# Reordering the first round's max units: prologue order, pair-and-quarter numbering, context splits and the fp16 identity copy

A Trainium2 kernel in raw Bass, reviewed for correctness before it was run.

## The reference

~~~python
import numpy as np
import jax
import jax.numpy as jnp
def _softmax(x, axis=-1):
    return jax.nn.softmax(x, axis=axis)
def _gelu(x):
    return jax.nn.gelu(x, approximate=True)
def _silu(x):
    return jax.nn.silu(x)
def _sigmoid(x):
    return jax.nn.sigmoid(x)
def _layernorm(x, axis=-1, eps=1e-05):
    m = jnp.mean(x, axis=axis, keepdims=True)
    v = jnp.var(x, axis=axis, keepdims=True)
    return (x - m) / jnp.sqrt(v + eps)
def _scatter_add(tgt, idx, src, axis=0):
    return tgt.at[idx].add(src)
def _segment_sum(src, seg, n):
    return jax.ops.segment_sum(src, seg, n)
kernel_name = 'mk_perceiver_d2_seqx_r4_1e10bf'
def setup_inputs(seed: int=0):
    np.random.seed(seed)
    _w = jnp.asarray
    def _rec_inputs():
        import jax
        import jax.numpy as jnp
        _rk = jax.random.key(seed)
        x = -0.0002928 + 1 * jax.random.normal(jax.random.fold_in(_rk, 1), (8, 64, 256), jnp.float32)
        _lenS = 64 - jax.random.randint(jax.random.fold_in(_rk, 7), (8,), 0, max(1, 64 // 4) + 1, jnp.int32)
        _lenS2 = 1601 - jax.random.randint(jax.random.fold_in(_rk, 8), (8,), 0, max(1, 1601 // 4) + 1, jnp.int32)
        _ctx_1024P = jax.random.normal(jax.random.fold_in(_rk, 11), (8, 16, 256), jnp.float32)
        _ctx_1024c = jax.random.dirichlet(jax.random.fold_in(_rk, 511), 0.3 * jnp.ones((16,), jnp.float32), (8, 1601))
        _ctx_1024t = jnp.einsum('bsk,bkd->bsd', _ctx_1024c, _ctx_1024P)
        _ctx_1024t = _ctx_1024t * jax.lax.rsqrt(jnp.mean(jnp.square(_ctx_1024t)) + 1e-12) * 0.953939
        ctx_1024 = -1.39393e-06 + 0.999914 * (_ctx_1024t + 0.3 * jax.random.normal(jax.random.fold_in(_rk, 611), (8, 1601, 256), jnp.float32))
        return (x, ctx_1024)
    x, ctx_1024 = _rec_inputs()
    def _L0_xattn_setup():
        import jax, jax.numpy as jnp
        import numpy as np
        D_MODEL = 256
        NUM_HEADS = 16
        HEAD_DIM = D_MODEL // NUM_HEADS
        BATCH = 2
        SEQ = 512
        def _split_heads(x):
            b, s, d = x.shape
            return x.reshape(b, s, NUM_HEADS, HEAD_DIM).transpose(0, 2, 1, 3)
        key = jax.random.key(seed)
        ks = jax.random.split(key, 7)
        s = 1.0 / np.sqrt(D_MODEL)
        return {'q': jax.random.normal(ks[0], (BATCH, SEQ, D_MODEL), jnp.float32), 'k': jax.random.normal(ks[1], (BATCH, SEQ, D_MODEL), jnp.float32), 'v': jax.random.normal(ks[2], (BATCH, SEQ, D_MODEL), jnp.float32), 'Wq': jax.random.normal(ks[3], (D_MODEL, D_MODEL), jnp.float32) * s, 'Wk': jax.random.normal(ks[4], (D_MODEL, D_MODEL), jnp.float32) * s, 'Wv': jax.random.normal(ks[5], (D_MODEL, D_MODEL), jnp.float32) * s, 'Wo': jax.random.normal(ks[6], (D_MODEL, D_MODEL), jnp.float32) * s}
    _L0_xattn_all = _L0_xattn_setup()
    _L0_xattn_in = {k: v for k, v in _L0_xattn_all.items() if k in ('Wq', 'Wk', 'Wv', 'Wo')}
    del _L0_xattn_all
    def _L0_attn_setup():
        import jax, jax.numpy as jnp
        import numpy as np
        HID = 256
        HEADS = 16
        HEAD_DIM = HID // HEADS
        key = jax.random.key(seed)
        ks = jax.random.split(key, 6)
        N, S = (4, 1024)
        scale = 1.0 / np.sqrt(HID)
        return {'x': jax.random.normal(ks[0], (N, S, HID), dtype=jnp.float32), 'Wq': jax.random.normal(ks[1], (HID, HID), dtype=jnp.float32) * scale, 'Wk': jax.random.normal(ks[2], (HID, HID), dtype=jnp.float32) * scale, 'Wv': jax.random.normal(ks[3], (HID, HID), dtype=jnp.float32) * scale, 'Wo': jax.random.normal(ks[4], (HID, HID), dtype=jnp.float32) * scale, 'bo': jnp.zeros((HID,), dtype=jnp.float32)}
    _L0_attn_all = _L0_attn_setup()
    _L0_attn_in = {k: v for k, v in _L0_attn_all.items() if k in ('Wq', 'Wk', 'Wv', 'Wo', 'bo')}
    del _L0_attn_all
    def _L0_ffn_setup():
        import jax, jax.numpy as jnp
        import numpy as np
        B, S, D, E = (4, 1024, 256, 8)
        key = jax.random.key(seed)
        k1, k2, k3, k4, k5 = jax.random.split(key, 5)
        scale = 1.0 / np.sqrt(D)
        return {'x': jax.random.normal(k1, (B, S, D), dtype=jnp.float32), 'Wg': jax.random.normal(k2, (D, D), dtype=jnp.float32) * scale, 'bg': jnp.zeros((D,), dtype=jnp.float32), 'We': jax.random.normal(k3, (E, D, D), dtype=jnp.float32) * scale, 'be': jnp.zeros((E, D), dtype=jnp.float32)}
    _L0_ffn_all = _L0_ffn_setup()
    _L0_ffn_in = {k: v for k, v in _L0_ffn_all.items() if k in ('Wg', 'bg', 'We', 'be')}
    del _L0_ffn_all
    def _L1_xattn_setup():
        import jax, jax.numpy as jnp
        import numpy as np
        D_MODEL = 256
        NUM_HEADS = 16
        D_K = D_MODEL // NUM_HEADS
        def _split_heads(x):
            B, S, _ = x.shape
            return x.reshape(B, S, NUM_HEADS, D_K).transpose(0, 2, 1, 3)
        key = jax.random.key(seed)
        ks = jax.random.split(key, 11)
        B, S = (2, 512)
        s = 1.0 / np.sqrt(D_MODEL)
        return {'Q': jax.random.normal(ks[0], (B, S, D_MODEL), jnp.float32), 'K': jax.random.normal(ks[1], (B, S, D_MODEL), jnp.float32), 'V': jax.random.normal(ks[2], (B, S, D_MODEL), jnp.float32), 'Wq': jax.random.normal(ks[3], (D_MODEL, D_MODEL), jnp.float32) * s, 'bq': jax.random.normal(ks[4], (D_MODEL,), jnp.float32) * s, 'Wk': jax.random.normal(ks[5], (D_MODEL, D_MODEL), jnp.float32) * s, 'bk': jax.random.normal(ks[6], (D_MODEL,), jnp.float32) * s, 'Wv': jax.random.normal(ks[7], (D_MODEL, D_MODEL), jnp.float32) * s, 'bv': jax.random.normal(ks[8], (D_MODEL,), jnp.float32) * s, 'Wo': jax.random.normal(ks[9], (D_MODEL, D_MODEL), jnp.float32) * s, 'bo': jax.random.normal(ks[10], (D_MODEL,), jnp.float32) * s}
    _L1_xattn_all = _L1_xattn_setup()
    _L1_xattn_in = {k: v for k, v in _L1_xattn_all.items() if k in ('Wq', 'bq', 'Wk', 'bk', 'Wv', 'bv', 'Wo', 'bo')}
    del _L1_xattn_all
    def _L1_attn_setup():
        import jax, jax.numpy as jnp
        import numpy as np
        LN_EPS = 1e-05
        CLAMP = 1000000.0
        key = jax.random.key(seed)
        k0, k1, k2, k3 = jax.random.split(key, 4)
        Bsz, L, D, N = (8, 512, 256, 64)
        x = jax.random.normal(k0, (Bsz, L, D), dtype=jnp.float32)
        A = jax.random.normal(k1, (N, N), dtype=jnp.float32) * 0.01
        B = jax.random.normal(k2, (N, D), dtype=jnp.float32) * 0.01
        C = jax.random.normal(k3, (D, N), dtype=jnp.float32) * 0.01
        gamma = jnp.ones((D,), dtype=jnp.float32)
        beta = jnp.zeros((D,), dtype=jnp.float32)
        return {'x': x, 'A': A, 'B': B, 'C': C, 'gamma': gamma, 'beta': beta}
    _L1_attn_all = _L1_attn_setup()
    _L1_attn_in = {k: v for k, v in _L1_attn_all.items() if k in ('A', 'B', 'C', 'gamma', 'beta')}
    del _L1_attn_all
    def _L1_ffn_setup():
        import jax, jax.numpy as jnp
        import numpy as np
        H = 256
        I = 1024
        E = 8
        K = 2
        B, S = (2, 512)
        def _moe_linear(x, router_w, expert_w):
            n_exp = router_w.shape[0]
            logits = x @ router_w.T
            vals, idx = jax.lax.top_k(logits, K)
            probs = jax.nn.softmax(vals, axis=-1)
            onehot = jax.nn.one_hot(idx, n_exp, dtype=x.dtype)
            combine = jnp.einsum('tk,tke->te', probs, onehot)
            out = jnp.zeros((x.shape[0], expert_w.shape[1]), x.dtype)
            for e in range(n_exp):
                out = out + combine[:, e:e + 1] * (x @ expert_w[e].T)
            return out
        key = jax.random.key(seed)
        ks = jax.random.split(key, 7)
        init = lambda k, shape, fan_in: jax.random.normal(k, shape, jnp.float32) / np.float32(np.sqrt(fan_in))
        return {'x': jax.random.normal(ks[0], (B, S, H), jnp.float32), 'router_gate': init(ks[1], (E, H), H), 'w_gate': init(ks[2], (E, I, H), H), 'router_up': init(ks[3], (E, H), H), 'w_up': init(ks[4], (E, I, H), H), 'router_down': init(ks[5], (E, I), I), 'w_down': init(ks[6], (E, H, I), I)}
    _L1_ffn_all = _L1_ffn_setup()
    _L1_ffn_in = {k: v for k, v in _L1_ffn_all.items() if k in ('router_gate', 'w_gate', 'router_up', 'w_up', 'router_down', 'w_down')}
    del _L1_ffn_all
    return {'x': x, 'ctx_1024': ctx_1024, 'L0_xattn_Wq': _L0_xattn_in['Wq'], 'L0_xattn_Wk': _L0_xattn_in['Wk'], 'L0_xattn_Wv': _L0_xattn_in['Wv'], 'L0_xattn_Wo': _L0_xattn_in['Wo'], 'L0_attn_Wq': _L0_attn_in['Wq'], 'L0_attn_Wk': _L0_attn_in['Wk'], 'L0_attn_Wv': _L0_attn_in['Wv'], 'L0_attn_Wo': _L0_attn_in['Wo'], 'L0_attn_bo': _L0_attn_in['bo'], 'L0_ffn_Wg': _L0_ffn_in['Wg'], 'L0_ffn_bg': _L0_ffn_in['bg'], 'L0_ffn_We': _L0_ffn_in['We'], 'L0_ffn_be': _L0_ffn_in['be'], 'L1_xattn_Wq': _L1_xattn_in['Wq'], 'L1_xattn_bq': _L1_xattn_in['bq'], 'L1_xattn_Wk': _L1_xattn_in['Wk'], 'L1_xattn_bk': _L1_xattn_in['bk'], 'L1_xattn_Wv': _L1_xattn_in['Wv'], 'L1_xattn_bv': _L1_xattn_in['bv'], 'L1_xattn_Wo': _L1_xattn_in['Wo'], 'L1_xattn_bo': _L1_xattn_in['bo'], 'L1_attn_A': _L1_attn_in['A'], 'L1_attn_B': _L1_attn_in['B'], 'L1_attn_C': _L1_attn_in['C'], 'L1_attn_gamma': _L1_attn_in['gamma'], 'L1_attn_beta': _L1_attn_in['beta'], 'L1_ffn_router_gate': _L1_ffn_in['router_gate'], 'L1_ffn_w_gate': _L1_ffn_in['w_gate'], 'L1_ffn_router_up': _L1_ffn_in['router_up'], 'L1_ffn_w_up': _L1_ffn_in['w_up'], 'L1_ffn_router_down': _L1_ffn_in['router_down'], 'L1_ffn_w_down': _L1_ffn_in['w_down']}
def reference(x, ctx_1024, L0_xattn_Wq, L0_xattn_Wk, L0_xattn_Wv, L0_xattn_Wo, L0_attn_Wq, L0_attn_Wk, L0_attn_Wv, L0_attn_Wo, L0_attn_bo, L0_ffn_Wg, L0_ffn_bg, L0_ffn_We, L0_ffn_be, L1_xattn_Wq, L1_xattn_bq, L1_xattn_Wk, L1_xattn_bk, L1_xattn_Wv, L1_xattn_bv, L1_xattn_Wo, L1_xattn_bo, L1_attn_A, L1_attn_B, L1_attn_C, L1_attn_gamma, L1_attn_beta, L1_ffn_router_gate, L1_ffn_w_gate, L1_ffn_router_up, L1_ffn_w_up, L1_ffn_router_down, L1_ffn_w_down):
    import jax
    import jax.numpy as jnp
    def _L0_xattn_ref(q, k, v, Wq, Wk, Wv, Wo):
        import jax, jax.numpy as jnp
        import numpy as np
        D_MODEL = 256
        NUM_HEADS = 16
        HEAD_DIM = D_MODEL // NUM_HEADS
        BATCH = 2
        SEQ = 512
        def _split_heads(x):
            b, s, d = x.shape
            return x.reshape(b, s, NUM_HEADS, HEAD_DIM).transpose(0, 2, 1, 3)
        qh = _split_heads(q @ Wq.T)
        kh = _split_heads(k @ Wk.T)
        vh = _split_heads(v @ Wv.T)
        scale = 1.0 / jnp.sqrt(jnp.asarray(HEAD_DIM, qh.dtype))
        scores = jnp.einsum('bhqd,bhkd->bhqk', qh, kh) * scale
        attn = jax.nn.softmax(scores, axis=-1)
        out = jnp.einsum('bhqk,bhkd->bhqd', attn, vh)
        out = out.transpose(0, 2, 1, 3).reshape(q.shape[0], q.shape[1], D_MODEL)
        return out @ Wo.T
    def _L0_attn_ref(x, Wq, Wk, Wv, Wo, bo):
        import jax, jax.numpy as jnp
        import numpy as np
        HID = 256
        HEADS = 16
        HEAD_DIM = HID // HEADS
        N, S, _ = x.shape
        q = (x @ Wq).reshape(N, S, HEADS, HEAD_DIM)
        k = (x @ Wk).reshape(N, S, HEADS, HEAD_DIM)
        v = (x @ Wv).reshape(N, S, HEADS, HEAD_DIM)
        q = jnp.swapaxes(q, 1, 2)
        k = jnp.swapaxes(k, 1, 2)
        v = jnp.swapaxes(v, 1, 2)
        energy = jnp.einsum('nahd,nbhd->nab', q, k)
        attention = jax.nn.softmax(energy / np.sqrt(HEAD_DIM), axis=2)
        out = jnp.einsum('nab,nbsd->nasd', attention, v)
        out = out.reshape(N, S, HID)
        return out @ Wo + bo
    def _L0_ffn_ref(x, Wg, bg, We, be):
        import jax, jax.numpy as jnp
        import numpy as np
        B, S, D, E = (4, 1024, 256, 8)
        probs = jax.nn.softmax(x @ Wg + bg, axis=-1)
        idx = jnp.argmax(probs, axis=-1)
        p = jnp.take_along_axis(probs, idx[..., None], axis=-1)[..., 0]
        e_idx = idx % We.shape[0]
        h = jax.nn.relu(jnp.einsum('bsd,edf->besf', x, We) + be[None, :, None, :])
        onehot = jax.nn.one_hot(e_idx, We.shape[0], dtype=x.dtype)
        out = jnp.einsum('besf,bse->bsf', h, onehot) * p[..., None]
        return out
    def _L1_xattn_ref(Q, K, V, Wq, bq, Wk, bk, Wv, bv, Wo, bo):
        import jax, jax.numpy as jnp
        import numpy as np
        D_MODEL = 256
        NUM_HEADS = 16
        D_K = D_MODEL // NUM_HEADS
        def _split_heads(x):
            B, S, _ = x.shape
            return x.reshape(B, S, NUM_HEADS, D_K).transpose(0, 2, 1, 3)
        q = _split_heads(Q @ Wq.T + bq)
        k = _split_heads(K @ Wk.T + bk)
        v = _split_heads(V @ Wv.T + bv)
        scale = 1.0 / jnp.sqrt(jnp.asarray(D_K, q.dtype))
        scores = jnp.einsum('bhqd,bhkd->bhqk', q, k) * scale
        attn = jax.nn.softmax(scores, axis=-1)
        out = jnp.einsum('bhqk,bhkd->bhqd', attn, v)
        B, H, S, dk = out.shape
        out = out.transpose(0, 2, 1, 3).reshape(B, S, H * dk)
        return out @ Wo.T + bo
    def _L1_attn_ref(x, A, B, C, gamma, beta):
        import jax, jax.numpy as jnp
        import numpy as np
        LN_EPS = 1e-05
        CLAMP = 1000000.0
        Bsz = x.shape[0]
        N = A.shape[0]
        uB = jnp.einsum('bld,nd->lbn', x, B)
        def step(state, u_t):
            s = state @ A.T + u_t
            return (s, s)
        init = jnp.zeros((Bsz, N), dtype=x.dtype)
        _, states = jax.lax.scan(step, init, uB)
        y = jnp.einsum('lbn,dn->bld', states, C)
        act = jax.nn.gelu(y, approximate=False)
        mean = jnp.mean(act, axis=-1, keepdims=True)
        var = jnp.var(act, axis=-1, keepdims=True)
        norm = (act - mean) / jnp.sqrt(var + LN_EPS) * gamma + beta
        return jnp.nan_to_num(norm, nan=0.0, posinf=CLAMP, neginf=-CLAMP)
    def _L1_ffn_ref(x, router_gate, w_gate, router_up, w_up, router_down, w_down):
        import jax, jax.numpy as jnp
        import numpy as np
        H = 256
        I = 1024
        E = 8
        K = 2
        B, S = (2, 512)
        def _moe_linear(x, router_w, expert_w):
            n_exp = router_w.shape[0]
            logits = x @ router_w.T
            vals, idx = jax.lax.top_k(logits, K)
            probs = jax.nn.softmax(vals, axis=-1)
            onehot = jax.nn.one_hot(idx, n_exp, dtype=x.dtype)
            combine = jnp.einsum('tk,tke->te', probs, onehot)
            out = jnp.zeros((x.shape[0], expert_w.shape[1]), x.dtype)
            for e in range(n_exp):
                out = out + combine[:, e:e + 1] * (x @ expert_w[e].T)
            return out
        b, s, h = x.shape
        xt = x.reshape(b * s, h)
        g = _moe_linear(xt, router_gate, w_gate)
        u = _moe_linear(xt, router_up, w_up)
        inter = jax.nn.silu(g) * u
        d = _moe_linear(inter, router_down, w_down)
        return d.reshape(b, s, h)
    x = x + _L0_xattn_ref(_layernorm(x, axis=-1), ctx_1024, ctx_1024, L0_xattn_Wq, L0_xattn_Wk, L0_xattn_Wv, L0_xattn_Wo)
    x = x + _L0_attn_ref(_layernorm(x, axis=-1), L0_attn_Wq, L0_attn_Wk, L0_attn_Wv, L0_attn_Wo, L0_attn_bo)
    x = x + _L0_ffn_ref(_layernorm(x, axis=-1), L0_ffn_Wg, L0_ffn_bg, L0_ffn_We, L0_ffn_be)
    x = x + _L1_xattn_ref(_layernorm(x, axis=-1), ctx_1024, ctx_1024, L1_xattn_Wq, L1_xattn_bq, L1_xattn_Wk, L1_xattn_bk, L1_xattn_Wv, L1_xattn_bv, L1_xattn_Wo, L1_xattn_bo)
    x = x + _L1_attn_ref(_layernorm(x, axis=-1), L1_attn_A, L1_attn_B, L1_attn_C, L1_attn_gamma, L1_attn_beta)
    x = x + _L1_ffn_ref(_layernorm(x, axis=-1), L1_ffn_router_gate, L1_ffn_w_gate, L1_ffn_router_up, L1_ffn_w_up, L1_ffn_router_down, L1_ffn_w_down)
    return x
_drawn_inputs = setup_inputs
def setup_inputs(seed=0):
    import zlib
    import numpy as np
    out = dict(_drawn_inputs(seed))
    spreads = {'L0_attn_bo': (0.0, 0.1),
     'L0_ffn_bg': (0.0, 0.464),
     'L0_ffn_be': (0.0, 0.697),
     'L1_attn_gamma': (1.0, 0.2),
     'L1_attn_beta': (0.0, 0.1)}
    factors = {'L1_xattn_bk': 8.0}
    for name, (base, spread) in spreads.items():
        noise = np.random.default_rng([zlib.crc32(name.encode()), seed]).standard_normal(out[name].shape)
        drawn = base * np.exp(spread * noise) if base else spread * noise
        out[name] = jnp.asarray(drawn.astype(out[name].dtype))
    for name, factor in factors.items():
        out[name] = (out[name] * factor).astype(out[name].dtype)
    return out
~~~

## The kernel before

This version passed the check below.

Parts that the change does not touch are left out, as marked.

~~~python
from contextlib import ExitStack
import concourse.bass as bass
import numpy as np
from concourse import mybir
F32 = mybir.dt.float32
F16 = mybir.dt.float16
U32 = mybir.dt.uint32
ALU = mybir.AluOpType
ACT = mybir.ActivationFunctionType
AX = mybir.AxisListType
P = 128
D = 256
KC = D // P
B = 8
G = 2 * B
NQ = 64
T = B * NQ
TT = T // P
H = 16
DH = D // H
NP = H // 2
S = 1601
KT = -(-S // P)
HALF = (S + 1) // 2
E = 8
FI = 1024
IT = FI // P
N = 64
BANK = 512
SIDE = 64
PARTS = 4
VW = DH + 1
GROUPS = H // 4
W_SCALE = 256.0
M_SCALE = 64.0
LN_EPS = 1e-5
F32_MAX = 3.4028234663852886e38
CLAMP = 1e6
HALVES = [(0, HALF), (HALF, S - HALF)]
TILE_ROWS = [min(P, S - P * k) for k in range(KT)]
QUARTERS = [(0, HALF - HALF // 2), (HALF - HALF // 2, HALF // 2), (HALF, HALF // 2), (HALF + HALF // 2, HALF // 2)]
QW = QUARTERS[0][1]
V_TILES = [range(2 * v, min(2 * v + 2, KT)) for v in range((KT + 1) // 2)]
K_UNITS, V_UNITS = 8, len(V_TILES)
PROLOGUE_UNITS = ("Q K0 K1 P0 P1 K2 P2 K3 P3 V0 P4 P5 K4 P6 P7 K5 P8 K6 P9 V1 P10 K7 P11 N0 P12 N1 P13 N2 P14 P15 "
                  "T N3").split()
FIRST_CTX_HIGH = {"K1": 4, "K3": 5, "V0": 6, "K4": 7}
FIRST_CTX_LOW = {"P2": 4, "P4": 5, "P6": 6, "P7": 7}
STEP_UNITS = {0: ["V2", "S", "P0", "W"],
              1: ["V3", "S", "P1", "W"],
              2: ["V4", "P2", "V5", "S", "P3"],
              3: ["W", "S", "P4"],
              4: ["K4", "S", "P5", "W", "O"],
              5: ["V6", "P6", "K5", "S", "P7", "W"],
              6: ["K6", "S", "P8", "W"],
              7: ["K7", "S", "P9", "W"],
              8: ["V0", "P10", "V1", "S", "P11", "W"],
              9: ["N0", "S", "P12", "W"],
              10: ["N1", "S", "P13", "W"],
              11: ["N2", "S", "P14", "W"],
              12: ["S", "P15", "N3", "W", "T"]}
WEIGH_AT = {0: (11,), 1: (12,), 3: (0, 1), **{k: (k - 2,) for k in range(4, KT)}}
SUMS_STEP, DIVIDE_STEP = 2, 5
SECOND_BANK = ("V3", "V5", "K4", "K5", "K7", "V1", "N1", "N3")
OWN_UNITS = ("V2", "V3", "V4", "V5", "V6")
CTX_STEPS = {3: 0, 5: 1, 7: 2, 9: 3}
PRING = 4
MID_START = 6
MID = {0: ["out"], 1: ["a_norm"], 2: ["a_turn"], 3: ["a_v"], 4: ["a_qk"], 5: ["a_e"], 6: ["a_p"], 7: ["a_w"],
       8: ["a_z"], 9: ["a_x"], 10: ["f_norm"], 13: ["f_turn"], 14: ["f_gate"], 15: ["f_pick"], 16: ["f_0"],
       17: ["f_1"], 18: ["f_2"], 19: ["f_3"], 20: ["f_end"], 21: ["q_norm"], 22: ["q_turn"], 23: ["q_make"],
       26: ["q_parts", "q_mask"], 27: ["q_store"]}
SSM = {0: ["out"], 1: ["s_norm"], 2: ["s_turn"], 3: ["s_u"], 4: ["s_0"], 5: ["s_1"], 6: ["s_2"], 7: ["s_3"],
       8: ["s_4"], 9: ["s_5"], 10: ["s_y"], 13: ["g_stats"], 16: ["g_norm"], 17: ["g_parts"], 18: ["g_clean"],
       19: ["m_stats"], 20: ["m_norm"], 21: ["m_turn"], 23: ["r_logits"], 29: ["r_pick"]}
SSM_THIRD = {0: ["out"], 1: ["s_norm"], 2: ["s_turn"], 3: ["s_u"], 4: ["s_0"], 5: ["s_1"], 6: ["s_2"], 7: ["s_3"],
             8: ["s_4"], 9: ["s_5"], 10: ["s_y"], 11: ["g_stats"], 12: ["g_norm"], 13: ["g_parts", "g_clean"],
             14: ["m_stats"], 15: ["m_norm"], 16: ["m_turn"], 17: ["r_logits"], 18: ["r_pick"]}
QUERIES = ["q_stats", "q_norm", "q_turn", "q_make", "q_parts", "q_mask", "q_store"]
FIRST = {(0, 0): 1, (1, 4): 2, (1, 9): 3}
STAGE_JOBS = 7
STAGE_AT = {(0, 2): 1, (0, 7): 2, (0, 10): 3, (0, 12): 4, (1, 2): 5, (1, 4): 6}
POWERS_AT = {(0, 7): 0, (0, 9): 1, (0, 11): 2, (0, 12): 3, (1, 0): 4}
SPLIT_AT = {(G - 1, 8): 0, (G - 1, 11): 1}
X = [(0, e, 0, 2) for e in range(E)] + [(0, e, 2, 3) for e in range(E)] + [(1, e, 0, 2) for e in range(2)] + \
    [(0, e, 3, 4) for e in range(E)] + [(1, e, 0, 2) for e in range(2, E)] + [(1, e, 2, 4) for e in range(E)]
X_AT = {(G - 1, k): i for i, k in enumerate((2, 4, 6, 9, 12))}
X_SECOND, X_THIRD, X_BOTH = 8, 18, 26
GATES = 4
GATE_PARTS = [(n, e, *tiles) for units, tiles in (((0, 1), (0, 2)), ((0, 1), (2, 3)), ((2,), (0, 2)), ((2,), (2, 3)),
                                                  ((3,), (0, 2)), ((3,), (2, 3))) for n in units for e in range(E)]
LAST_GATE_PARTS = [(n, e, 3, 4) for n in range(GATES) for e in range(E)]
TAIL = ("x5 g O g x6 y5 g y6 g x7 g y7 h2 out x8 h3 g g g g g y8 s_norm s_turn l2 g s_u x9 g s_0 y9 x10 g s_1 y10 x11 g "
        "s_2 y11 x12 g s_3 y12 x13 g s_4 y13 x14 g s_5 y14 x15 s_y y15 x16 g g g g g_stats y16 x17 g g g g g_norm "
        "g g g g g_parts g_clean m_stats y17 g g g g g m_norm m_turn l3 g r_logits g g g g g g g g g g g r_pick").split()
for e in range(E):
    TAIL += ["g"] * min(2, len(GATE_PARTS) - TAIL.count("g")) + [f"x{X_THIRD + e}", f"y{X_THIRD + e}"]
TAIL += ["g"] * (len(GATE_PARTS) - TAIL.count("g"))
TOKENS_AT = dict(zip((1, 3, 5, 7, 9, 15, 17, 19, 21, 23, 25, 27, 29, 30), range(X_BOTH, len(X))))
for n in range(len(LAST_GATE_PARTS)):
    TAIL.append("d")
    if n in TOKENS_AT:
        TAIL += [f"x{TOKENS_AT[n]}", f"y{TOKENS_AT[n]}"]
    if n == 9:
        TAIL += [f"h{GATES}", f"l{GATES}"]
for w in range(GATES + 1, 2 * GATES):
    TAIL += [f"h{w}", f"l{w}"]
UNITS = [(0, it) for it in range(GATES)] + [(1, it) for it in range(GATES)] + \
        [(r, it) for it in range(GATES, IT) for r in range(2)]
W_RING = 4
def events(g, k):
    at = KT * g + k
    found = []
    for start, t in FIRST.items():
        n = at - KT * start[0] - start[1]
        if 0 <= n < len(QUERIES):
            found.append((QUERIES[n], 0, t))
    if (g, k) in STAGE_AT:
        found.append(("stage", 0, STAGE_AT[g, k]))
    if (g, k) in POWERS_AT:
        found.append(("power", 0, POWERS_AT[g, k]))
    for t in range(TT):
        found += [(name, int(name[0] == "q"), t) for name in MID.get(at - KT * (2 * t + 2) - MID_START, [])]
    for t in range(TT - 1):
        ticks = SSM if t < 2 else SSM_THIRD
        found += [(name, 1, t) for name in ticks.get(at - KT * (B + 2 * t + 2) - MID_START, [])]
    if (g, k) in X_AT:
        found.append(("x", 1, X_AT[g, k]))
    if (g, k) in SPLIT_AT:
        found.append(("w", 1, SPLIT_AT[g, k]))
    return found
LAST = [(name, 1, TT - 1) for name in TAIL if name in [m for n in SSM for m in SSM[n]]]
def scores_first(units):
    at = units.index("S")
    if at and units[at - 1][0] in "KNV":
        return units[:at - 1] + ["S", units[at - 1]] + units[at + 1:]
    return units
def round_of(name, g):
    return g + (0 if name in OWN_UNITS else {"O": -1, "N": 2}.get(name[0], 1))
def has_unit(name, g):
    return name in ("S", "W") or 0 <= round_of(name, g) < G
def turn_index(name, layer, t):
    return {"q": 6 + 3 * t if layer else t, "a": 4 + 3 * t, "f": 5 + 3 * t, "s": 16 + 2 * t, "m": 17 + 2 * t}[name[0]]
def stats_index(name, layer, t):
    return {"q": 6 + 3 * t if layer else t, "a": 4 + 3 * t, "f": 5 + 3 * t, "s": 16 + 3 * t, "g": 17 + 3 * t,
            "m": 18 + 3 * t}[name[0]]
def place(name, prologue):
    if name[0] in "KNV":
        return int(name[1:]) % 2 if prologue else int(name in SECOND_BANK)
    return 3 if prologue and name[0] == "P" and int(name[1:]) % 2 else 2
def read_by(name, r):
    i = int(name[1:] or 0)
    return {"K": ("khi_done", K_UNITS * r + i + 1), "N": ("khi_done", K_UNITS * r + i + 1),
            "V": ("v_done", V_UNITS * r + i + 1), "P": ("max_done", 2 * NP * r + i + 1),
            "T": ("row_done", r + 1), "O": ("oT_done", 2 * r + 2)}[name[0]]
def event_read_by(name, layer, t):
    if name.endswith("_turn"):
        return "xnT_ready", turn_index(name, layer, t) + 1
    if name[:2] == "f_" and name[2:].isdigit():
        return "f_r", 8 * t + 2 * int(name[2:]) + 2
    if name[:2] == "s_" and name[2:].isdigit():
        return "scan", 7 * t + int(name[2:]) + 2
    return {"out": ("x_added", TT * layer + t + 1), "a_v": ("a_v", t + 1), "a_qk": ("a_qk", t + 1),
            "a_e": ("a_exp", t + 1), "a_w": ("a_wT", t + 1), "a_z": ("a_z", t + 1), "a_x": ("a_added", t + 1),
            "f_gate": ("f_m", t + 1), "q_make": ("q32_done", TT * layer + t + 1), "s_u": ("scan", 7 * t + 1),
            "s_y": ("gelu", t + 1), "r_logits": ("lgm_in", t + 1), "power": ("am_pow", t + 1)}.get(name)
def users_before():
    before, last = {}, {3: ("q32_done", 1)}
    for name in PROLOGUE_UNITS:
        if name == "Q":
            continue
        r, at = (1 if name[0] == "N" else 0), place(name, True)
        before[name, r] = last.get(at)
        last[at] = read_by(name, r)
    before["q_turn", 0, 0], before["q_make", 0, 0] = None, event_read_by("q_turn", 0, 0)
    for g in range(G):
        for k in range(KT):
            for name in STEP_UNITS[k]:
                if name in ("S", "W") or not has_unit(name, g):
                    continue
                r, at = round_of(name, g), 3 if name == "O" else place(name, False)
                before[name, r] = last.get(at)
                last[at] = read_by(name, r)
            for event in events(g, k):
                if event_read_by(*event):
                    before[event] = last[3]
                    last[3] = event_read_by(*event)
    before["O", G - 1] = last[3]
    last[3] = read_by("O", G - 1)
    for event in LAST:
        if event_read_by(*event):
            before[event] = last[3]
            last[3] = event_read_by(*event)
    return before
BEFORE = users_before()
def pairs_and_quarter(i):
    return (i // 4, i % 4) if i < NP else (NP // 2 + i % 2, (i - NP) // 2)
def ctx_slot(n):
    return n % 4 if n < 2 * 4 else n % 2
def ctx_last(n):
    return max([m for m in range(n) if ctx_slot(m) == ctx_slot(n)], default=None)
def ctx_loads(n):
    return sum(ctx_slot(m) == ctx_slot(n) for m in range(n + 1))
def build(nc, d, out):
    with ExitStack() as ctx:
        def sb(stack, name, shape, dt=F32):
            return stack.enter_context(nc.sbuf_tensor(name, shape, dt))
        sems = {}
        def sem(name):
            if name not in sems:
                sems[name] = ctx.enter_context(nc.semaphore(name))
            return sems[name]
        def need(eng, name, value):
            if value > 0:
                eng.wait_ge(sem(name), value)
        x = sb(ctx, "x", [P, TT, D])
        oT = sb(ctx, "oT", [P, GROUPS, P])
        with ExitStack() as s:
            xg = sb(s, "xg", [P, 2, 2, D])
        wkh, wkl, wvh, wvl = [], [], [], []
        for i in range(2):
            wkh.append(sb(ctx, f"wkh{i}", [P, KC, D], F16))
            wkl.append(sb(ctx, f"wkl{i}", [P, KC, D], F16))
            wvh.append(sb(ctx, f"wvh{i}", [P, KC, D], F16))
            wvl.append(sb(ctx, f"wvl{i}", [P, KC, D], F16))
        wq = sb(ctx, "wq", [P, KC, D])
        wo = sb(ctx, "wo", [P, GROUPS, D])
        ident = sb(ctx, "ident", [P, P])
        ident16 = sb(ctx, "ident16", [P, P], F16)
        small = sb(ctx, "small", [P, 24])
        bias = sb(ctx, "bias", [P, 2, 2])
        rows = sb(ctx, "rows", [P, 4, D])
        sel = sb(ctx, "sel", [P, P])
        half = sb(ctx, "half", [P, 1])
        table = sb(ctx, "table", [P, 1])
        bT = sb(ctx, "bT", [P, KC, N])
        cT = sb(ctx, "cT", [N, D])
        rw = sb(ctx, "rw", [P, KC, 2, E])
        rdw = sb(ctx, "rdw", [P, IT, E])
        lgm = sb(ctx, "lgm", [P, 3 * TT, E])
        top = sb(ctx, "top", [P, 3 * TT, 8])
        topi = sb(ctx, "topi", [P, 3 * TT, 8], U32)
        topf = sb(ctx, "topf", [P, 3 * TT, 2])
        pr = sb(ctx, "pr", [P, 3 * TT, 2])
        prt = sb(ctx, "prt", [P, 3 * TT, 2])
        cmb = sb(ctx, "cmb", [P, 3 * TT, E])
        cmb2 = sb(ctx, "cmb2", [P, 3 * TT, E])
        SM_IOTA, SM_MIX, SM_HEAD = 2, 10, 18
        with ExitStack() as s:
            am = sb(s, "am", [N, 6, 2, N])
        fb = sb(ctx, "fb", [P, E * D], F16)
        ones16 = sb(ctx, "ones16", [P, P], F16)
        fb32 = sb(ctx, "fb32", [P, E * D // P])
        fbp = sb(ctx, "fbp", [P, 2, E * D // P], F16)
        xn = sb(ctx, "xn", [P, D])
        xnT = sb(ctx, "xnT", [P, KC, P])
        xh = sb(ctx, "xh", [P, KC, P], F16)
        xl = sb(ctx, "xl", [P, KC, P], F16)
        st = sb(ctx, "st", [P, 6])
        mv = sb(ctx, "mv", [P, 2])
        ve = sb(ctx, "ve", [P, 1])
        rstd = sb(ctx, "rstd", [P, 1])
        with ExitStack() as s:
            f_s = sb(s, "f_s", [P, 3])
            f_t = sb(s, "f_t", [P, 8])
            f_i = sb(s, "f_i", [P, 8], U32)
            f_m = sb(s, "f_m", [P, 1], U32)
            f_f = sb(s, "f_f", [P, 1])
            f_w = sb(s, "f_w", [P, E])
            lg = sb(s, "lg", [P, D])
            ex = sb(s, "ex", [P, D])
            f_y = sb(s, "f_y", [P, 4, D])
        with ExitStack() as s:
            st_s = sb(s, "st_s", [N, 2, NQ])
            g_a = sb(s, "g_a", [P, D])
            g_n = sb(s, "g_n", [P, D])
            g_m = sb(s, "g_m", [P, D])
# ... lines 278 to 311 left out
        with ExitStack() as s:
            w32 = sb(s, "w32", [P, 3, KC * E * P])
        ks = [sb(ctx, "ks0", [P, NP, S], F16)]
        with ExitStack() as s:
            xch.append(sb(s, "xch1", [P, E, KC, T], F16))
            xcl.append(sb(s, "xcl1", [P, E, KC, T], F16))
            wh = sb(s, "wh", [P, W_RING, KC * E * P], F16)
            wl = sb(s, "wl", [P, W_RING, KC * E * P], F16)
        ks.append(sb(ctx, "ks1", [P, NP, S], F16))
        ch, cl = [sb(ctx, "ch0", [P, KC, S], F16)], [sb(ctx, "cl0", [P, KC, S], F16)]
        kh = sb(ctx, "kh", [P, 2, S], F16)
# ... lines 323 to 334 left out
        p32 = sb(ctx, "p32", [P, PRING, H * NQ])
        qcur = [sb(ctx, f"qcur{i}", [P, NP, NQ], F16) for i in range(2)]
        qbcur = [sb(ctx, f"qbcur{i}", [P, 2, 2, P], F16) for i in range(2)]
        mpart = sb(ctx, "mpart", [P, NP, 4])
        m32 = sb(ctx, "m32", [P, NP])
        m16 = sb(ctx, "m16", [P, NP], F16)
        rinv = sb(ctx, "rinv", [P, GROUPS, NQ])
        osum = sb(ctx, "osum", [P, GROUPS, NQ])
        ps = ctx.enter_context(nc.psum_tensor("ps", [P, 8, BANK], F32))
# ... lines 344 to 367 left out
        def _(sp):
# ... lines 369 to 398 left out
            def load_queries(r):
# ... lines 400 to 404 left out
                for n, part in enumerate((0, 0, 1)):
                    heads = d["qscratch"][layer, part, :, NQ * b:NQ * b + NQ]
                    load(qcur[r % 2][n + 1:P:PARTS, :, :], heads.rearrange("(j i) q -> i j q", j=NP), "qcur_in")
            def load_high_queries(r):
                layer, b = r // B, r % B
                sp.wait_ge(sem("q_out"), 48 * (TT * layer + b // 2 + 1))
                need(sp, "p_mm", 2 * NP * (r - 1) if r > 1 else 0)
                load(qbcur[r % 2][:, :, :, :], d["qbscratch"][layer, :, b, :, :, :], f"qbcur_in{r % 2}")
            def store_queries(layer, t):
# ... lines 414 to 583 left out
        def _(pe):
# ... lines 585 to 629 left out
            def t_unit(r, o):
                if r == 0:
                    pe.wait_ge(sem("const_ready"), 1)
                pe.wait_ge(sem("m_ready"), r + 1)
                for j in range(NP):
                    last = mm(o[0:1, P * j:P * j + P], m16[:, j:j + 1], ident16[:, :], True, True)
                last.then_inc(sem("t_mm"), 1)
            def o_unit(r):
# ... lines 638 to 654 left out
            def scores(g, k):
# ... lines 656 to 663 left out
                need(pe, "exp_done", 2 * KT * g + 2 * k)
                for j in range(NP):
                    for side in range(2):
                        rr = slice(SIDE * side, SIDE * side + SIDE)
                        last = mm(ps[0:n, side, NQ * j:NQ * j + NQ], ks[u][rr, j, P * k:P * k + n], qcur[u][rr, j, :],
                                  True, True)
                        if j == NP - 1:
                            last.then_inc(sem("main_mm"), 1)
            def weigh(g, k):
# ... lines 673 to 689 left out
            def transpose_tokens(i):
                r, e, t0, t1 = X[i]
                if i == 0:
                    pe.wait_ge(sem("max_done"), 2 * NP * G)
                    pe.wait_ge(sem("row_done"), G)
                elif i == X_SECOND:
# ... lines 696 to 698 left out
                for t in range(t1 - t0):
                    for kc in range(KC):
                        o = ps[:, token_bank(i), P * (2 * kc + t):P * (2 * kc + t) + P]
                        last = nc.tensor.transpose(o, xg[:, i % 2, t, P * kc:P * kc + P], ident[:, :])
                last.then_inc(sem("xcT_mm"), 1)
            def gate_part(n, e, t0, t1):
# ... lines 705 to 717 left out
            def event(name, layer, t):
# ... lines 719 to 724 left out
                if name.endswith("_turn"):
                    pe.wait_ge(sem("xn_ready"), turn_index(name, layer, t) + 1)
                    src = xm[:, t, :] if name[0] == "m" else xn[:, :]
                    for kc in range(KC):
                        last = nc.tensor.transpose(mid[:, P * kc:P * kc + P], src[:, P * kc:P * kc + P], ident[:, :])
                    last.then_inc(sem("xnT_mm"), 1)
                elif name == "out":
# ... lines 732 to 763 left out
                elif name == "a_w":
                    pe.wait_ge(sem("a_w_in"), 16 * (t + 1))
                    pe.wait_ge(sem("a_mT"), t + 1)
                    for kc in range(KC):
                        nc.tensor.transpose(mid[:, P * kc:P * kc + P], a_w[:, P * kc:P * kc + P], ident[:, :])
                    nc.tensor.transpose(mid[:, D:D + P], a_mT[:, :], ident[:, :]).then_inc(sem("a_w_mm"), 1)
                elif name == "a_z":
                    project(mid[:, 0:D], [a_wT[:, kc, :] for kc in range(KC)],
# ... lines 772 to 800 left out
                elif name == "r_logits":
                    pe.wait_ge(sem("rw_in"), 32)
                    project(mid[:, 0:2 * E], xT, [rw[:, kc, :, :].rearrange("p r e -> p (r e)") for kc in range(KC)])\
                        .then_inc(sem("r_mm"), 1)
            pe.wait_ge(sem("ident_in"), 16)
            for name in PROLOGUE_UNITS:
                if name == "Q":
                    event("q_turn", 0, 0)
# ... lines 809 to 870 left out
            for t in range(TT):
                last = nc.tensor.transpose(ps[:, 0, E * t:E * t + E], ldT[:, P * t:P * t + P], ident[0:E, 0:E])
            last.then_inc(sem("ld_mm"), 1)
            for e in range(E):
# ... lines 875 to 893 left out
        def _(act):
# ... lines 895 to 916 left out
            def after_unit(name, r, prologue=False):
# ... lines 918 to 938 left out
                elif letter == "T":
# ... lines 940 to 942 left out
                    for side in range(2):
                        ins = nc.scalar.activation(qcur[r % 2][SIDE * side:SIDE * side + 1, :, :],
                                                   o[0:1, :].rearrange("p (j s q) -> p s j q", j=NP, s=2)[:, side],
                                                   ACT.Copy, scale=-1.0)
                    ins.then_inc(sem("row_done"), 1)
# ... lines 948 to 954 left out
            def split_w(w):
                act.wait_ge(sem(f"w_in{w % 3}"), 16 * (w // 3 + 1))
                if w == 0:
                    for mt in range(2):
                        act.wait_ge(sem(f"stacked{mt}"), 16 * 12 * G)
                    act.wait_ge(sem("p_mm"), 2 * NP * G)
                    act.wait_ge(sem("klo_done"), K_UNITS * G)
                    act.wait_ge(sem("v_mm"), V_UNITS * G)
# ... lines 963 to 985 left out
            def event(name, layer, t):
# ... lines 987 to 1063 left out
                elif name == "x":
                    split_tokens(t)
            act.dma_start(ident[:, :], d["ident"]).then_inc(sem("ident_in"), 16)
            act.dma_start(wq[:, :, :], d["wq"][0]).then_inc(sem("wq0_in"), 16)
            split_stage(0)
# ... lines 1069 to 1073 left out
            split_ctx(3)
            for name in PROLOGUE_UNITS:
                if name != "Q":
                    after_unit(name, int(name[0] == "N"), True)
# ... lines 1078 to 1121 left out
        def _(dve):
# ... lines 1123 to 1157 left out
            def after_unit(name, r, prologue=False):
# ... lines 1159 to 1172 left out
                elif letter == "P":
                    j0, quarter = pairs_and_quarter(i)
                    w = QUARTERS[quarter][1]
                    dve.wait_ge(sem("p_mm"), 2 * NP * r + i + 1)
                    if i == 0:
                        need(dve, "m32_done", r)
# ... lines 1179 to 1181 left out
                elif letter == "T":
                    dve.wait_ge(sem("max_done"), 2 * NP * (r + 1))
                    need(dve, "m_ready", r)
                    nc.vector.reduce_max(m32[:, :], mpart[:, :, :], AX.X).then_inc(sem("m32_done"), 1)
# ... lines 1186 to 1301 left out
                    link(nc.vector.reciprocal(f_s[:, 2:3], f_s[:, 1:2]))
                    nc.vector.max_index(f_i[:, :], f_t[:, :], ex[:, :])
                    link(nc.vector.tensor_scalar(f_s[:, 1:2], f_s[:, 2:3], 1 / W_SCALE, None, ALU.mult))
                    nc.vector.tensor_tensor(f_s[:, 2:3], f_s[:, 1:2], f_t[:, 0:1], ALU.mult)
                    link(nc.vector.tensor_scalar(f_m[:, :], f_i[:, 0:1], E - 1, None, ALU.bitwise_and))
                    link(nc.vector.tensor_copy(f_f[:, :], f_m[:, :]))
                    nc.vector.tensor_scalar(f_w[:, :], small[:, SM_IOTA:SM_IOTA + E], f_f[:, 0:1], f_s[:, 2:3],
                                            ALU.is_equal, ALU.mult).then_inc(sem("f_w"), 1)
                elif name in ("f_1", "f_2", "f_3"):
                    add_expert_pair(t, int(name[2]) - 1)
                elif name == "f_end":
                    add_expert_pair(t, 3)
                    dve.wait_ge(sem("f_add"), 8 * t + 8)
                    stats(xt)
                elif name == "q_parts":
                    q = TT * layer + t
                    dve.wait_ge(sem("qh_done"), q + 1)
                    need(dve, "q_out", 48 * q)
                    nc.vector.tensor_tensor(ql[:, :, :], q32[:, :, :], qh[:, :, :], ALU.subtract)\
                      .then_inc(sem("ql_done"), 1)
                elif name in ("q_mask", "q_store") and not layer:
                    for n in range(2) if name == "q_mask" else range(2, 4):
                        ins = nc.vector.tensor_scalar(qb[:, :, :, n // 2, n % 2, :],
                                                      qh[:, :, :].rearrange("p m (b q) -> p b m q", b=2),
                                                      small[:, SM_HEAD + n:SM_HEAD + n + 1], None, ALU.mult)
                    if name == "q_store":
                        ins.then_inc(sem("qb_ready"), 1)
                elif name in ("s_0", "s_1", "s_2", "s_3", "s_4", "s_5"):
                    i = int(name[2])
                    back = 1 << i
                    dve.wait_ge(sem("scan_mm"), 6 * t + i + 1)
                    nc.vector.tensor_tensor(st_s[:, :, back:NQ], st_s[:, :, back:NQ],
                                            mid[0:N, 0:2 * (NQ - back)].rearrange("n (b q) -> n b q", b=2),
                                            ALU.add).then_inc(sem("scan"), 1)
                elif name == "g_stats":
                    dve.wait_ge(sem("gelu"), t + 1)
                    stats(g_a[:, :])
                elif name == "g_norm":
                    link(norm(stats_index(name, layer, t), g_n[:, :], g_a[:, :]))
                    if t == 0:
                        dve.wait_ge(sem("gamma_in"), 16)
                    link(nc.vector.tensor_tensor(g_a[:, :], g_n[:, :], rows[:, 0, :], ALU.mult))
                    link(nc.vector.tensor_tensor(g_n[:, :], g_a[:, :], rows[:, 1, :], ALU.add))
                elif name == "g_parts":
                    link(nc.vector.tensor_scalar(g_f[:, :], g_n[:, :], 0.0, 0.0, ALU.mult, ALU.is_equal))
                    nc.vector.tensor_scalar(g_m[:, :], g_n[:, :], F32_MAX, None, ALU.is_gt)
                    link(nc.vector.tensor_tensor(g_z[:, :], xt, g_n[:, :], ALU.add))
                elif name == "g_clean":
                    nc.vector.copy_predicated(xt, g_f[:, :], g_z[:, :])
                    link(nc.vector.scalar_tensor_tensor(g_a[:, :], g_n[:, :], -F32_MAX, g_m[:, :], ALU.is_lt,
                                                        ALU.subtract))
                    link(nc.vector.scalar_tensor_tensor(xt, g_a[:, :], -CLAMP, xt, ALU.mult, ALU.add))
                elif name in ("q_stats", "m_stats"):
                    stats(xt)
                elif name == "r_logits":
                    dve.wait_ge(sem("r_mm"), t + 1)
                    nc.vector.tensor_copy(lgm[:, t:2 * TT:TT, :], mid[:, 0:2 * E].rearrange("p (r e) -> p r e", r=2))\
                      .then_inc(sem("lgm_in"), 1)
                    dve.wait_ge(sem("lgm_in"), t + 1)
                    leading_two(slice(t, 2 * TT, TT), t)
                elif name == "r_pick":
                    combine(slice(t, 2 * TT, TT), t)
                    nc.vector.nop().then_inc(sem("cmb_done"), 1)
                elif name == "x":
                    split_tokens(t)
            dve.wait_ge(sem("x_in"), 16)
            event("q_stats", 0, 0)
            event("q_norm", 0, 0)
            split_stage(0)
            split_ctx(0)
            split_ctx(1)
            dve.wait_ge(sem("const_in"), 80)
            event("q_parts", 0, 0)
            event("q_mask", 0, 0)
            event("q_store", 0, 0)
            dve.wait_ge(sem("qb_ready"), 1)
            nc.vector.tensor_copy(qbcur[0][:, :, :, :].rearrange("p m w (h q) -> p m w h q", h=2), qb[:, 0, :, :, :, :])\
              .then_inc(sem("qbcur_first"), 1)
            split_ctx(2)
            split_ctx(3)
            dve.wait_ge(sem("ident_in"), 16)
            nc.vector.tensor_copy(ident16[:, :], ident[:, :]).then_inc(sem("const_ready"), 1)
            for name in PROLOGUE_UNITS:
                if name != "Q":
                    after_unit(name, int(name[0] == "N"), True)
                if name in FIRST_CTX_LOW:
                    split_ctx(FIRST_CTX_LOW[name])
            nc.vector.memset(fb[64:97, :], 0.0).then_inc(sem("fb_clear"), 1)
            nc.vector.memset(ones16[64:97, :], 1.0).then_inc(sem("ones16"), 1)
            dve.wait_ge(sem("v_ones"), 1)
            dve.wait_ge(sem("max_done"), 2 * NP)
            nc.vector.memset(pvb, 0.0).then_inc(sem("pv_clear"), 1)
            for g in range(G):
                for k in range(KT):
                    for name in STEP_UNITS[k]:
                        if name not in ("S", "W") and has_unit(name, g):
                            after_unit(name, round_of(name, g))
                        if k == SUMS_STEP and name == "P2" and g:
                            take_sums(g - 1)
                    if k == DIVIDE_STEP and g:
                        divide(g - 1, 1)
                    if k in CTX_STEPS and g + 2 < B:
                        split_ctx(4 * (g + 2) + CTX_STEPS[k])
                    for name, layer, t in events(g, k):
                        event(name, layer, t)
            take_sums(G - 1)
            for item in TAIL:
                if item == "O":
                    for half in range(2):
                        divide(G - 1, half)
                elif item[0] in "yl":
                    event("x" if item[0] == "y" else "w", 1, int(item[1:]))
                elif item[0] == "x":
                    continue
                else:
                    event(item, 1, TT - 1)
            for it in range(IT):
                if it >= GATES:
                    split_w(2 * it + W_RING)
                g_ps, u_ps = ps[:, gate_bank(it), :], ps[:, up_bank(it), :]
                dve.wait_ge(sem("sg"), it + 1)
                link(nc.vector.tensor_scalar(sg[:, 1, :], sg[:, 0, :], 1.0, None, ALU.add))
                link(nc.vector.reciprocal(sg[:, 2, :], sg[:, 1, :]))
                link(nc.vector.tensor_tensor(sg[:, 1, :], sg[:, 2, :], g_ps, ALU.mult))
                dve.wait_ge(sem("gu_mm"), UNITS.index((1, it)) + 1)
                if it >= 2:
                    dve.wait_ge(sem("ilo_done"), it - 1)
                    dve.wait_ge(sem("rd_mm"), it - 1)
                nc.vector.scalar_tensor_tensor(i32[:, it % 2, :], u_ps, 1 / (W_SCALE * W_SCALE), sg[:, 1, :],
                                               ALU.mult, ALU.mult).then_inc(sem("inter"), 1)
                if it < GATES:
                    split_w(2 * W_RING + it)
                elif it < IT - 1:
                    split_w(2 * it + 1 + W_RING)
            split_w(2 * IT + W_RING - 1)
            dve.wait_ge(sem("ld_mm"), 1)
            link(nc.vector.tensor_copy(lgm[:, 2 * TT:3 * TT, :],
                                       ps[:, 0, 0:E * TT].rearrange("p (t e) -> p t e", t=TT)))
            leading_two(slice(2 * TT, 3 * TT), TT)
            combine(slice(2 * TT, 3 * TT), TT)
            link(nc.vector.tensor_scalar(cmb2[:, 2 * TT:3 * TT, :], cmb[:, 2 * TT:3 * TT, :], 1 / W_SCALE, None,
                                         ALU.mult))
            for e in range(E):
                if e < E - 1:
                    dve.wait_ge(sem("d_mm"), e + 1)
                if e + W_RING < E:
                    split_w(2 * IT + e + W_RING)
                need(dve, "y_added", e)
                for t in range(TT):
                    if e == E - 1:
                        dve.wait_ge(sem("d_last"), t + 1)
                    o = down_place(e, t)
                    ins = nc.vector.scalar_tensor_tensor(x[:, t, :], o, cmb2[:, 2 * TT + t, e:e + 1], x[:, t, :],
                                                         ALU.mult, ALU.add)
                    if e == E - 1:
                        ins.then_inc(sem("x_final"), 1)
                if e < E - 1:
                    ins.then_inc(sem("y_added"), 1)
def lay_out(a):
    def chunks(w):
        return w.reshape(-1, P, w.shape[1]).transpose(1, 0, 2)
    d = {}
    d["x"] = a["x"].reshape(TT, P, D).transpose(1, 0, 2)
    d["ctxT"] = a["ctx_1024"].transpose(0, 2, 1).reshape(B, KC, P, S).transpose(0, 2, 1, 3)
    d["wkv"] = np.stack([np.stack([chunks(a[f"L{i}_xattn_Wk"].T), chunks(a[f"L{i}_xattn_Wv"].T)], 2) for i in range(2)])
    d["wq"] = np.stack([chunks(a[f"L{i}_xattn_Wq"].T) for i in range(2)])
    wo = np.zeros((2, 4, 2 * DH, GROUPS, D), np.float32)
    for i in range(2):
# ... lines 1470 to 1487 left out
    d["wd"] = a["L1_ffn_w_down"].reshape(E, D, IT, P).transpose(0, 3, 2, 1).reshape(E, P, IT * D)
    d["ident"] = np.eye(P, dtype=np.float32)
    small = np.zeros((P, 24), np.float32)
    small[:, 2:2 + E] = np.arange(E)
# ... lines 1492 to 1495 left out
    d["small"] = small
    ones = np.zeros((2, DH, NP, S), np.float16)
    ones[:, 0] = M_SCALE
    d["ones"] = ones.reshape(2 * DH, NP, S)
    return {k: np.ascontiguousarray(w) for k, w in d.items()}
def kernel(**inputs):
# ... lines 1502 to 1505 left out
    d = {k: nc.dram_tensor(f"in_{k}", w.shape, mybir.dt.from_np(w.dtype), kind="ExternalInput").ap()
         for k, w in arrays.items()}
    d["scratch"] = nc.dram_tensor("scratch", (B, H, NQ, DH), F32, kind="Internal").ap()
    d["fbparts"] = nc.dram_tensor("fbparts", (2, E * D), mybir.dt.float16, kind="Internal").ap()
    d["cparts"] = nc.dram_tensor("cparts", (B, 2, P, KC, S), mybir.dt.float16, kind="Internal").ap()
    d["qscratch"] = nc.dram_tensor("qscratch", (2, 2, D, T), mybir.dt.float16, kind="Internal").ap()
    d["qbscratch"] = nc.dram_tensor("qbscratch", (2, P, B, 2, 2, 2 * NQ), mybir.dt.float16, kind="Internal").ap()
    out = nc.dram_tensor("out", (T, D), F32, kind="ExternalOutput").ap()
# ... lines 1514 to 1517 left out
~~~

## The change

The change reorders the max-finding P units so that both units of one key quarter run together, and each K unit unlocks two P units as soon as its quarter is ready. The prologue list is interleaved again to match, with T moved ahead of the last two N units. The Vector engine's low-part context splits for the second batch move to later P units. The fp16 identity copy, first needed by T, moves from just ahead of the Vector engine's loop over the prologue units to just after P11.

~~~diff
--- before.py
+++ after.py
@@ -41,12 +41,12 @@
 QUARTERS = [(0, HALF - HALF // 2), (HALF - HALF // 2, HALF // 2), (HALF, HALF // 2), (HALF + HALF // 2, HALF // 2)]
 QW = QUARTERS[0][1]
 V_TILES = [range(2 * v, min(2 * v + 2, KT)) for v in range((KT + 1) // 2)]
 K_UNITS, V_UNITS = 8, len(V_TILES)
-PROLOGUE_UNITS = ("Q K0 K1 P0 P1 K2 P2 K3 P3 V0 P4 P5 K4 P6 P7 K5 P8 K6 P9 V1 P10 K7 P11 N0 P12 N1 P13 N2 P14 P15 "
-                  "T N3").split()
+PROLOGUE_UNITS = ("Q K0 K1 P0 P1 K2 P2 P3 K3 P4 V0 P5 P6 K4 P7 K5 P8 P9 K6 P10 V1 P11 K7 P12 P13 N0 P14 N1 P15 T N2 "
+                  "N3").split()
 FIRST_CTX_HIGH = {"K1": 4, "K3": 5, "V0": 6, "K4": 7}
-FIRST_CTX_LOW = {"P2": 4, "P4": 5, "P6": 6, "P7": 7}
+FIRST_CTX_LOW = {"P4": 4, "P6": 5, "P8": 6, "P10": 7}
 STEP_UNITS = {0: ["V2", "S", "P0", "W"],
               1: ["V3", "S", "P1", "W"],
               2: ["V4", "P2", "V5", "S", "P3"],
               3: ["W", "S", "P4"],
@@ -193,9 +193,9 @@
             last[3] = event_read_by(*event)
     return before
 BEFORE = users_before()
 def pairs_and_quarter(i):
-    return (i // 4, i % 4) if i < NP else (NP // 2 + i % 2, (i - NP) // 2)
+    return 2 * (i // 8) + i % 2, i % 8 // 2
 def ctx_slot(n):
     return n % 4 if n < 2 * 4 else n % 2
 def ctx_last(n):
     return max([m for m in range(n) if ctx_slot(m) == ctx_slot(n)], default=None)
@@ -1378,15 +1378,16 @@
             nc.vector.tensor_copy(qbcur[0][:, :, :, :].rearrange("p m w (h q) -> p m w h q", h=2), qb[:, 0, :, :, :, :])\
               .then_inc(sem("qbcur_first"), 1)
             split_ctx(2)
             split_ctx(3)
-            dve.wait_ge(sem("ident_in"), 16)
-            nc.vector.tensor_copy(ident16[:, :], ident[:, :]).then_inc(sem("const_ready"), 1)
             for name in PROLOGUE_UNITS:
                 if name != "Q":
                     after_unit(name, int(name[0] == "N"), True)
                 if name in FIRST_CTX_LOW:
                     split_ctx(FIRST_CTX_LOW[name])
+                if name == "P11":
+                    dve.wait_ge(sem("ident_in"), 16)
+                    nc.vector.tensor_copy(ident16[:, :], ident[:, :]).then_inc(sem("const_ready"), 1)
             nc.vector.memset(fb[64:97, :], 0.0).then_inc(sem("fb_clear"), 1)
             nc.vector.memset(ones16[64:97, :], 1.0).then_inc(sem("ones16"), 1)
             dve.wait_ge(sem("v_ones"), 1)
             dve.wait_ge(sem("max_done"), 2 * NP)
~~~

## The check

The check is the build for the chip, then a run in the instruction-level simulator with its race detector on. The run must end, and the outputs must be finite and agree with the reference within bounds. The ways it can end:

A. it passes
B. a data race: two accesses to the same memory (SBUF, PSUM or DRAM) that nothing orders, a PSUM bank conflict among them
C. a semaphore race: a wait that different increments can meet, or an increment or clear that is not ordered with a wait and can change what the wait sees
D. deadlock or hang: instructions wait on each other for ever, whether the build finds the cycle, the simulator stops, or the run times out
E. NaN or inf turns up in an output or on the way
F. wrong values: finite, but they differ from the reference by more than the check allows
G. a read of memory that was never written or still holds another tile's data, or an access out of bounds
H. the build refuses the kernel: no space, an operand or instruction that the hardware rules do not allow, or a check of the builder such as low-precision accumulation
I. the chip stops the program with an error

## The review, before the run

**Which pairs a P unit covers.** There are 2·NP = 16 P units per round, and `mpart` is `[P, NP, 4]`, which is 32 pair-quarter cells. Each unit must therefore fill two pairs of one quarter. The code that uses `j0` is partly left out, but the old numbering fixes what it means.

The old function gave `j0` in {0, 1} for i < 8 and `NP // 2 + i % 2`, so {4, 5}, for i ≥ 8. The one fixed offset that turns {0, 1, 4, 5} into all eight pairs is +2: (0,2), (1,3), (4,6), (5,7). `qbcur` agrees: its 2 chunks × 2 masked pairs over two 64-row halves give pair 4m + 2·half + w, and `j0` = 4m + w.

**The new function.** `2 * (i // 8) + i % 2` gives:
- P0–P7: `j0` alternates 0, 1 and quarters run 0,0,1,1,2,2,3,3. This is correct.
- P8–P15: `j0` alternates 2, 3, where 4, 5 is needed.

With the unchanged +2 partner, the later units fill (2,4) and (3,5). Pairs 2 and 3 are written a second time, and pairs 6 and 7 never. The multiplier should be `NP // 2`. The new prologue order also assumes chunk 1 for P8 onward, since P8 and P9 come after K4.

**Consequence.** `max_done` still counts 16, so no wait notices. `nc.vector.reduce_max(m32[:, :], mpart[:, :, :], AX.X)` reads all eight pairs. No visible line initialises `mpart`, and it is allocated late, so columns 6 and 7 should still hold the simulator's NaN fill. `m32[:, 6:8]` becomes NaN and passes into `m16`.

`t_unit` transposes each pair alone, so the NaN stays in pairs 6 and 7, which are heads 12–15. ACT copies it into their `qcur` rows, scores and exps become NaN, and the output projection spreads it over all of D. A wrong but finite maximum might cancel in the softmax; a NaN in its place cannot.

If the hidden P code indexes `qbcur` with `j0 % 4`, values 2 and 3 exceed its size-2 axis and the build could stop first. A `j0 % 2` or per-half form would build.

**Checked and found safe**
- Prologue K order, as intended: P0/P1 need K0, P2/P3 K1, P4/P5 K2, P6/P7 K3, P8/P9 K4, P10/P11 K5, P12/P13 K6, P14/P15 K7. Each K precedes its P units in the new list.
- Main loop: P8 at step 6 follows K4 at step 4, P10 follows K5, P12 follows K6, and P14 at step 11 follows K7. `STEP_UNITS` need not change.
- `kh` reuse: N0 starts after P7, the last intended chunk-0 reader. Even if P8–P15 read chunk 0, each N unit follows the P units of its quarter on PE. The Trainium skill page "TensorE: Matmul & The Clock Gate" says matmuls complete in program order.
- PSUM: `users_before()` walks the new `PROLOGUE_UNITS`, so bank hand-offs are recomputed. Odd P units still use place 3, and the `pvb` memset still waits `max_done` 2·NP.
- `const_ready`: the increment now follows P11 on DVE. The visible waiter is `t_unit(0)`, after P15 on PE, and P0–P11 do not need `ident16`, so there is no cycle there.
- T before N2: DVE reduces, PE transposes and ACT evacuates in that order. N2 waits on N0's evacuation, which precedes T on ACT.
- `FIRST_CTX_LOW`: splits 4–7 stay in order and come after P4, P6, P8 and P10, all before N0.
- Quarter widths: every (`j0`, quarter) combination occurs once, with width at most 401, inside one bank.

The place that deserves the least trust is the multiplier in `pairs_and_quarter`.

Chances: A 8%, B 3%, C 1%, D 3%, E 63%, F 5%, G 9%, H 7%, I 1%.

Forecast: E

## The result

The version read memory that it had not written, or went out of bounds.

~~~text
RuntimeError: Attempt to read data for sbuf tensor mpart (id: 118) accessed memory that's partially uninitialized
~~~

## The repair

A later version passed the same check. Against the failing version:

~~~diff
--- before.py
+++ after.py
@@ -188,19 +188,19 @@
     before["O", G - 1] = last[3]
     last[3] = read_by("O", G - 1)
     for event in LAST:
         if event_read_by(*event):
             before[event] = last[3]
             last[3] = event_read_by(*event)
     return before
 BEFORE = users_before()
 def pairs_and_quarter(i):
-    return 2 * (i // 8) + i % 2, i % 8 // 2
+    return NP // 2 * (i // NP) + i % 2, i % NP // 2
 def ctx_slot(n):
     return n % 4 if n < 2 * 4 else n % 2
 def ctx_last(n):
     return max([m for m in range(n) if ctx_slot(m) == ctx_slot(n)], default=None)
 def ctx_loads(n):
     return sum(ctx_slot(m) == ctx_slot(n) for m in range(n + 1))
 def build(nc, d, out):
     with ExitStack() as ctx:
         def sb(stack, name, shape, dt=F32):
~~~

## Why

**The fault.** The cause is the first value returned by `return 2 * (i // 8) + i % 2, i % 8 // 2`. The P units fill `mpart`, declared `[P, NP, 4]`: 8 pairs by 4 quarters, or 32 columns. A round has 2·NP = 16 P units, so full coverage needs two columns per unit.

The lines that compute and write these columns are left out, so the second pair of a unit is an inference. The old numbering, which passed, gave `j0` in {0, 1, 4, 5}. With one fixed partner offset, only +2 covers all eight pairs: (0,2), (1,3), (4,6), (5,7).

The changed function gives:
- P0–P7: `j0` 0, 1 in each of four quarters, so pairs 0, 2, 1, 3. This is right.
- P8–P15: `j0` 2, 3 in each quarter, so pairs 2, 4, 3, 5. It should have been 4, 5.

Sixteen units still make 32 column writes, but only 24 are distinct. The eight columns of pairs 2 and 3 are written twice, and the eight columns of pairs 6 and 7 never.

Nothing in the synchronisation notices. `max_done` counts units, so `dve.wait_ge(sem("max_done"), 2 * NP * (r + 1))` is met. At T of round 0 the Vector engine then runs `nc.vector.reduce_max(m32[:, :], mpart[:, :, :], AX.X)`, which reads all 32 columns. The simulator stops with `Attempt to read data for sbuf tensor mpart (id: 118) accessed memory that's partially uninitialized`. The word "partially" fits 24 written columns beside 8 unwritten ones.

**The repair.** The whole repair is one line: `return NP // 2 * (i // NP) + i % 2, i % NP // 2`. With NP = 8 the factor becomes 4, so P8–P15 get `j0` 4, 5 and the pairs (4,6), (5,7). Every column is now written once per round. Writing `NP` in place of the literal 8 changes no value, and the quarter expression returns the same numbers as before.

This is a cure, not a silenced check. No memset of `mpart` was added; the missing maxima are computed, and the repaired version also agreed with the reference.

The new `PROLOGUE_UNITS`, the new `FIRST_CTX_LOW` and the later `ident16` copy are unchanged in the version that passed. They have nothing to do with this failure.

**Not settled.** The message names the tensor, not the instruction. `reduce_max` is the only reader of `mpart` printed, but others could stand in the left-out lines. How P8–P15 addressed `qbcur` with the wrong `j0`, and so what they wrote into pairs 2 to 5, is not shown either.

## On a chip

The missing maxima would be missing on a chip too: by the code, `reduce_max` would take whatever bytes lay in the columns of pairs 6 and 7, and the scores of heads 12–15 would be shifted by that value, harmlessly if it left the exponentials in range and ruinously if it made them overflow, vanish or turn into NaN. This rests on the kernel's code and on the inferred pair layout; no chip run is shown.

## The review in hindsight

The review found the cause. The step that decided it was counting: 32 cells, 16 units, the old `j0` set {0, 1, 4, 5} against the new {0, 1, 2, 3}, hence "Pairs 2 and 3 are written a second time, and pairs 6 and 7 never." It also named the multiplier and the value it should have, `NP // 2`, which is the repair.

It chose E where the result is G. The step that went wrong is "`m32[:, 6:8]` becomes NaN and passes into `m16`." That takes the read for granted and follows the NaN through `m16`, `qcur` and the softmax. The review had already established that no P unit wrote those columns and that `reduce_max` reads all of them. The first bad event was therefore the read itself, one step before any NaN arithmetic, and the message shows that the simulator refused a read of `mpart`. The question was how the version fails first, so the unwritten read should have outweighed its consequence; it was given 9% against 63%.

The possible build refusal over `qbcur` did not occur. The review had rightly made it depend on code that is left out.

## What to carry to other kernels

When a function that maps a unit number to a slice is rewritten, list every cell that the units write and compare the list with what the consumer reads. A semaphore that counts units stays satisfied when two units write one cell and another cell is left out. The multiplier in such a function has to be derived afresh for the new numbering, with the partner offset of each unit included. When a cell turns out never to be written, look first at the instruction that reads it, because the simulator may stop there before any NaN spreads.
